# A change to a kernel

A Trainium2 kernel in Tile. Each change is traced through the code before it is run; then its result is given, and at the end why.

## The inputs

The reference program's inputs, by name, type and shape:

~~~text
x: float32 [16, 1024, 128]
adj: float32 [16, 1024, 1024]
nodemask: int32 [16, 1024]
L0_gnn_Wv: float32 [128, 128]
L0_gnn_bv: float32 [128]
L0_gnn_Wk: float32 [128, 128]
L0_gnn_bk: float32 [128]
L0_gnn_Wq: float32 [128, 128]
L0_gnn_bq: float32 [128]
L0_gnn_Wo: float32 [128, 128]
L0_gnn_bo: float32 [128]
L1_gnn_Wr1: float32 [128, 128]
L1_gnn_Wx1: float32 [128, 128]
L1_gnn_b1: float32 [128]
L1_gnn_g1: float32 [128]
L1_gnn_be1: float32 [128]
L1_gnn_Wr2: float32 [128, 128]
L1_gnn_Wx2: float32 [128, 128]
L1_gnn_b2: float32 [128]
L1_gnn_g2: float32 [128]
L1_gnn_be2: float32 [128]
L1_gnn_Wr3: float32 [128, 128]
L1_gnn_Wx3: float32 [128, 128]
L1_gnn_b3: float32 [128]
L1_gnn_g3: float32 [128]
L1_gnn_be3: float32 [128]
L1_gnn_Wl: float32 [384, 128]
L1_gnn_bl: float32 [128]
~~~

## The kernel

This version passes the check below. Parts that the changes do not touch are left out, as marked.

~~~python
from contextlib import ExitStack
import concourse.bass as bass
import concourse.tile as tile
from concourse import mybir
from concourse._compat import with_exitstack
F32 = mybir.dt.float32
BF = mybir.dt.bfloat16
H16 = mybir.dt.float16
I32 = mybir.dt.int32
AF = mybir.ActivationFunctionType
OP = mybir.AluOpType
AX = mybir.AxisListType
P = 128
# ... lines 14 to 20 left out
S = 2 * P
ITER = 7
# ... lines 23 to 26 left out
GROUP = 4
# ... lines 28 to 34 left out
def _advance(gen, n=1):
    for _ in range(n):
# ... lines 37 to 39 left out
class Clock:
    def __init__(self):
        self.now, self.queue = 0, []
    def later(self, n, fn):
        self.queue.append((self.now + n, fn))
# ... lines 45 to 50 left out
    def _run(self, is_due):
        due = sorted((q for q in self.queue if is_due(q[0])), key=lambda q: q[0])
        self.queue = [q for q in self.queue if not is_due(q[0])]
        for _, fn in due:
            fn()
class Dilation:
    def __init__(self, tc, adj, accT, ones, jp, identf, pool, psum, rows, rows_psum, clock):
# ... lines 58 to 71 left out
        self.after = const("d_after", [P, P], BF)
        nc.vector.tensor_scalar(self.after, jp, 0.0, None, op0=OP.is_lt)
        nc.vector.scalar_tensor_tensor(self.after, self.identb, BIG, self.after, op0=OP.mult, op1=OP.add)
# ... lines 75 to 78 left out
        self.half = const("d_half", [P, 1], BF)
        nc.vector.memset(self.half, 0.5)
        self.one_k = const("d_one_k", [P, 1])
        nc.vector.memset(self.one_k, -ONE_K)
        ii = const("d_ii", [P, S], I32)
        nc.gpsimd.iota(ii, pattern=[[1, S]], base=1, channel_multiplier=0)
        self.iota = const("d_iota", [P, S], H16)
# ... lines 86 to 96 left out
        self.neghalf = const("d_neghalf", [P, 1], BF)
        nc.vector.memset(self.neghalf, -0.5)
# ... lines 99 to 106 left out
        self.code = const("d_code", [P, B, S], H16)
# ... lines 108 to 184 left out
    def sort(self, b0):
        nc = self.nc
        small = lambda name, shape, dtype=F32: self.pool.tile(shape, dtype, name=name)
        both = slice(b0, b0 + 2)
        away = self.away[b0 // 2 % 2]
# ... lines 190 to 213 left out
        nc.vector.tensor_add(pos, pos, special)
        yield
        nc.vector.tensor_add(rank[:, :, 1, :], rank[:, :, 1, :], core)
        for i in range(2):
            nc.vector.tensor_sub(tmp, rank[:, :, i, :], pos)
            nc.vector.tensor_mul(tmp, tmp, kind[:, :, i, :])
            nc.vector.tensor_add(pos, pos, tmp)
            yield
        nc.vector.tensor_copy(self.slot[:, both, :], pos)
        nc.vector.tensor_add(tmp, kind[:, :, 0, :], kind[:, :, 1, :])
        pick = small("pick", [P, 2, NB])
        nc.vector.scalar_tensor_tensor(pick, pos, 1.0, tmp, op0=OP.add, op1=OP.mult)
        self.pick[b0] = pick
        yield
    def gather(self, b):
        nc = self.nc
        used = self.used[:, b:b + 1]
        onehot = self.pool.tile([P, NB, S], H16, name="onehot", bufs=1)
        for k in range(NB):
            nc.vector.tensor_scalar(onehot[:, k, :], self.iota, self.pick[b - b % 2][:, b % 2, k:k + 1], None, op0=OP.is_equal)
            if k % 2:
                yield
        pi = self.bank([P, 1], F32)
        for k in range(NB):
            nc.tensor.matmul(pi, onehot[:, k, :P], self.node16[:, k:k + 1], start=(k == 0), stop=(k == NB - 1))
        yield
        row = self.pool.tile([P, 1], I32, name="row")
        nc.vector.tensor_scalar(row, pi, float(b * N), None, op0=OP.add)
        rows = self.pool.tile([P, N], F32, name="rows", bufs=1)
        nc.gpsimd.indirect_dma_start(out=rows, out_offset=None, in_=self.adj.rearrange("b n m -> (b n) m"),
                                     in_offset=bass.IndirectOffsetOnAxis(ap=row[:, 0:1], axis=0))
        yield
        left = self.pool.tile([P, N], H16, name="left", bufs=1)
        nc.vector.tensor_tensor_scan(left[:, ::-1], rows[:, ::-1], rows[:, ::-1], 0.0, op0=OP.add, op1=OP.bypass)
        yield
        codes = self.pool.tile([P, N], H16, name="codes", bufs=1)
        nc.vector.scalar_tensor_tensor(codes, rows, 1023.0, left, op0=OP.mult, op1=OP.add)
        yield
        pt = self.bank([P, NB, P], H16)
        for k in range(NB):
            nc.tensor.transpose(pt[:, k, :], codes[:, k * P:(k + 1) * P], self.identh)
        yield
        turned = self.pool.tile([P, NB, P], H16, name="turned", bufs=1)
        for h in range(2):
            nc.scalar.activation(turned[:, 4 * h:4 * h + 4, :], pt[:, 4 * h:4 * h + 4, :], AF.Copy)
            yield
        pq = self.bank([P, S], F32)
        for k in range(NB):
            nc.tensor.matmul(pq, turned[:, k, :], onehot[:, k, :], start=(k == 0), stop=(k == NB - 1))
        yield
        dg = self.pool.tile([P, P], BF, name="dg")
        nc.vector.scalar_tensor_tensor(dg, pq[:, :P], used, self.identf, op0=OP.mult, op1=OP.mult,
                                       accum_out=self.dcode[:, b:b + 1])
        nc.vector.tensor_scalar(self.own[:, b, :], dg, 512.0, None, op0=OP.is_gt)
        nc.vector.scalar_tensor_tensor(self.code[:, b, :P], pq[:, :P], used, self.up, op0=OP.mult, op1=OP.mult)
        nc.scalar.activation(self.code[:, b, P:], pq[:, P:], AF.Copy, scale=used)
        yield
    def solve(self, b0, b1):
        nc = self.nc
        G, start = b1 - b0, b0
        small = lambda name, bufs=1: self.pool.tile([P, B], F32, name=name, bufs=bufs)[:, :G]
        base, even, past, skip, mid, half = (small(f"s{i}") for i in range(6))
        theta, hit = (self.pool.tile([P, GROUP], H16, name=n, bufs=1) for n in ("theta", "hit"))
        theta, hit = theta[:, :G], hit[:, :G]
        nc.vector.tensor_scalar(base, self.dcode[:, b0:b1], 0.5, -511.75, op0=OP.mult, op1=OP.add)
        y = base
        def thresholds(y):
            nc.vector.tensor_scalar(half, y, ROUND, ROUND, op0=OP.add, op1=OP.subtract)
            nc.vector.tensor_tensor(even, y, half, op=OP.is_lt)
            nc.vector.tensor_scalar(past, y, 5.0, 8192.0, op0=OP.is_lt, op1=OP.mult)
            yield
            nc.vector.scalar_tensor_tensor(skip, y, 5.0, even, op0=OP.is_gt, op1=OP.mult)
            nc.vector.scalar_tensor_tensor(mid, y, 0.5, past, op0=OP.is_gt, op1=OP.mult)
            nc.vector.scalar_tensor_tensor(theta, skip, 1023.5, mid, op0=OP.add, op1=OP.add)
            nc.vector.scalar_tensor_tensor(hit, half, 1024.0, past, op0=OP.add, op1=OP.add)
        def masks(b0, b1, width):
            G = b1 - b0
            m1, m2 = (self.pool.tile([P, GROUP, P] if width == P else [P, 1, width], BF, name=f"{n}_{width}",
                                     bufs=1 if width == P else 2)[:, :G] for n in ("m1", "m2"))
            code = self.code[:, b0:b1, :width]
# ... lines 294 to 322 stand in the diff
        yield from thresholds(y)
        yield
        thl, htl, um1, u = (small(f"t{i}") for i in range(4))
        nc.vector.tensor_scalar(um1, used, -4.0 * BIG, 5.0 * BIG - 1024.0, op0=OP.mult, op1=OP.add)
        nc.vector.tensor_add(thl, theta, um1)
        nc.vector.scalar_tensor_tensor(htl, half, BIG + 1.0, past, op0=OP.add, op1=OP.add)
        nc.vector.tensor_scalar(u, self.dcode[:, b0:b1], -1023.0, None, op0=OP.add)
        nc.vector.tensor_scalar(um1, self.dcode[:, b0:b1], -1024.0, None, op0=OP.add)
        slots = self.pool.tile([P, 2], F32, name="slots", bufs=1)
# ... lines 332 to 365 stand in the diff
            rd = self.pool.tile([P, 2], F32, name="rd")
            nc.vector.tensor_scalar(rd[:, 0:1], kd, 1.0, None, op0=OP.max)
            nc.vector.reciprocal(rd[:, 1:2], rd[:, 0:1])
# ... lines 369 to 375 stand in the diff
            nc.scalar.activation(self.accT[:, b, :], pt, AF.Copy)
            yield
    def verdict(self, nodemask, keep, recips):
        nc = self.nc
        good = self.pool.tile([P, 9], F32, name="good", bufs=1)
        nm = self.pool.tile([P, P], I32, name="nm", bufs=1)
        nc.sync.dma_start(nm, nodemask.rearrange("b (k i) -> (b k) i", i=P))
        yield
        wide = lambda: self.pool.tile([P, P], F32, name="wide", bufs=2)
        flat = lambda t: t.rearrange("p a b -> p (a b)")
        w = wide()
        nc.vector.tensor_add(w, flat(self.deg), flat(self.zeros))
        nc.vector.tensor_scalar(w, w, float(N), None, op0=OP.subtract)
        v = wide()
        nc.vector.tensor_mul(v, w, w)
        nc.vector.tensor_scalar(v, v, 0.25, None, op0=OP.is_lt)
        nc.vector.tensor_reduce(good[:, 0:1], v, axis=AX.X, op=OP.min)
        yield
        w = wide()
        nc.vector.tensor_scalar(w, flat(self.odd), 0.5, None, op0=OP.is_lt)
        v = wide()
        nc.vector.tensor_scalar(v, flat(self.diagonal), 0.5, None, op0=OP.is_gt)
        nc.vector.tensor_mul(w, w, v)
        nc.vector.tensor_reduce(good[:, 1:2], w, axis=AX.X, op=OP.min)
        yield
        for i, (src, limit, op) in enumerate(((self.sizes[:, :, 0], P + 0.5, OP.is_lt),
                                              (self.sizes[:, :, 1], S + 0.5, OP.is_lt), (self.moved, 0.5, OP.is_lt))):
            w = wide()
            nc.vector.tensor_scalar(w[:, :B], src, limit, None, op0=op)
            nc.vector.tensor_reduce(good[:, 2 + i:3 + i], w[:, :B], axis=AX.X, op=OP.min)
            yield
        w = wide()
        nc.vector.tensor_scalar(w, nm, 0.0, None, op0=OP.not_equal)
        v = wide()
        nc.vector.tensor_scalar(v, nm, 1.0, None, op0=OP.is_equal)
        nc.vector.tensor_mul(w, w, v)
        nc.vector.tensor_reduce(good[:, 5:6], w, axis=AX.X, op=OP.min)
        yield
        w = wide()
        nc.vector.tensor_scalar(w, flat(recips), 1e-37, None, op0=OP.is_gt)
        v = wide()
        nc.vector.tensor_scalar(v, flat(recips), 2.0, None, op0=OP.is_lt)
        nc.vector.tensor_mul(w, w, v)
        nc.vector.tensor_reduce(good[:, 6:7], w, axis=AX.X, op=OP.min)
        nc.vector.tensor_reduce(good[:, 7:8], good[:, 0:7], axis=AX.X, op=OP.min)
        bad = self.pool.tile([P, 1], BF, name="bad", bufs=1)
        nc.vector.tensor_scalar(bad, good[:, 7:8], -1.0, 1.0, op0=OP.mult, op1=OP.add)
        yield
        pb = self.bank([P, 1], F32)
        nc.tensor.matmul(pb, self.onesb, bad, start=True, stop=True)
        yield
        self.flag = keep.tile([P, 1], I32, name="flag")
        nc.vector.tensor_copy(self.flag, pb)
        yield
@with_exitstack
def gnn_kernel(ctx: ExitStack, tc: tile.TileContext, a, out):
    nc = tc.nc
    with tc.tile_pool(name="verdict", bufs=1) as vp:
        flag = fast(tc, a, out, vp)
        bad = nc.values_load(flag[0:1, 0:1])
    tc.strict_bb_all_engine_barrier()
    with tc.If(bad > 0):
        general(tc, a, out)
@with_exitstack
def fast(ctx: ExitStack, tc: tile.TileContext, a, out, vp):
    nc = tc.nc
    x_in, adj = a["x"], a["adj"]
    ctx.enter_context(tc.manual_schedule())
    consts = ctx.enter_context(tc.tile_pool(name="consts", bufs=1))
    dram = ctx.enter_context(tc.tile_pool(name="dram", bufs=1, space=bass.MemoryType.DRAM))
    x2_d = [dram.tile([N, XW], F32, name=f"x2_d{b}") for b in range(B)]
    jp = consts.tile([P, P], I32, name="jp")
    nc.gpsimd.iota(jp, pattern=[[1, P]], base=0, channel_multiplier=-1)
    identf = consts.tile([P, P], F32, name="identf")
    nc.vector.tensor_scalar(identf, jp, 0.0, None, op0=OP.is_equal)
    eps = consts.tile([P, 1], F32, name="eps")
    nc.vector.memset(eps, EPS)
    full = consts.tile([P, P], BF, name="full")
    nc.vector.memset(full, 1.0)
    def apart(d, own, *others):
# ... lines 456 to 550 left out
    with ExitStack() as s1:
        att = s1.enter_context(tc.tile_pool(name="att", bufs=2))
        aps = s1.enter_context(tc.tile_pool(name="aps", bufs=2, space=PSUM))
# ... lines 554 to 561 left out
        def project(b):
            xt = X[b]
            hn = att.tile([P, NB, D], F32, name="hn", bufs=1)
            hT = att.tile([P, N], F32, name="hT", bufs=1)
            at = dict(name="pm", bufs=1) if b else dict(name="ps", bufs=2)
            ln = att.tile([P, 2, NB // 2, 2], F32, name="ln")
            engine = nc.gpsimd if b else nc.vector
            yield from moments(xt, att, ln[:, 0], ln[:, 1], engine)
            yield from normalize(engine, hn, xt, ln[:, 0], ln[:, 1])
            yield from transposed(hn, hT, lambda: aps, at["name"], at["bufs"])
            Q[b] = att.tile([P, N], F32, name="qT")
            K[b] = att.tile([P, N], F32, name="kT")
            vT = att.tile([P, N], F32, name="hn", bufs=1)
            V[b] = att.tile([P, NB, D + 1], F32, name="vw")
            nc.vector.memset(V[b][:, :, D], 1.0)
            for w, bias, o in ((wq, bq, Q[b]), (wk, bk, K[b]), (wv, bv, vT)):
                if o is vT:
                    at = dict(name="pm", bufs=1)
                for g in range(2):
                    pp = aps.tile([P, 512], F32, **at)
                    nc.tensor.matmul(pp, w, hT[:, 512 * g:512 * g + 512], start=True, stop=True)
                    later(1, lambda g=g, pp=pp, bias=bias, o=o: nc.scalar.activation(
                        o[:, 512 * g:512 * g + 512], pp, AF.Relu, bias=bias))
                    yield
            for g in range(2):
                pp = aps.tile([P, 4, P], F32, **at)
                for k in range(4):
                    j = 4 * g + k
                    nc.tensor.matmul(pp[:, k, :], vT[:, j * P:(j + 1) * P], wo, start=True, stop=True)
                later(1, lambda g=g, pp=pp: nc.vector.tensor_add(V[b][:, 4 * g:4 * g + 4, :D], pp,
                                                                 bo[:, None, :].to_broadcast([P, 4, P])))
                yield
        def norms_of_x2(b, small):
            halves = lambda c: X[b][:, :, c].rearrange("p (a t) -> p a t", t=2)
            yield from moments(X[b], small, halves(D + 1), halves(D + 2))
        def scores(b, g, k):
            p = aps.tile([P, 512], F32, name="ps")
            c = slice(512 * g, 512 * g + 512)
            nc.tensor.matmul(p, K[b][:, k * P:(k + 1) * P], Q[b][:, c], start=True, stop=True)
            e = att.tile([P, 512], F32, name="e", bufs=16)
            later(1, lambda: nc.scalar.activation(e, p, AF.Exp))
            later(2, lambda: nc.vector.tensor_mul(e, e, AB_[b][:, k, c]))
            return e
        pairs = {}
        def values(b, g, E, i, part):
            q = 4 * g + i
            if q % 2 == 0 and part == 0:
                pairs[b] = aps.tile([P, 2, D + 1], F32, name="po")
            po = pairs[b]
            for k in range(2 * part, 2 * part + 2):
                nc.tensor.matmul(po[:, q % 2, :], E[k][:, i * P:(i + 1) * P], V[b][:, k, :], start=(k == 0),
                                 stop=(k == NB - 1))
            if part < 3 or q % 2 == 0:
                return
            o = att.tile([P, 2, D], F32, name="o")
            rec = recips[:, b, q - 1:q + 1]
            x = X[b][:, q - 1:q + 1, :D]
            later(1, lambda: nc.vector.reciprocal(rec, po[:, :, D]))
            for h in range(2):
                later(2 + h, lambda h=h: nc.scalar.activation(o[:, h, :], po[:, h, :D], AF.Relu, scale=rec[:, h:h + 1]))
            later(5, lambda: nc.vector.tensor_add(x, x, o))
        def store(b):
            for k in range(NB):
                scatter(x2_d[b], dil.slot[:, b, k:k + 1], X[b][:, k, :], f"x2_{b}")
                yield
            X.pop(b)
        every = lambda first, n, by: [first + by * j for j in range(n)]
        AT_PROJECT = [m + every(m[4] + 4, 4, 1) + every(m[4] + 12, 10, 3)
                      for m in ([1, 9, 14, 15, 16], [0, 1, 3, 5, 6])]
        AT_LOAD = every(1, 2 * NB, 3)
        AT_BOUND = [[0] + [first + 3 * (j // 2) + j % 2 for j in range(2 * NB)] for first in (9, 3)]
        AT_MIRRORS = ([20, 23, 29, 33, 35, 39, 42, 44], [13, 16, 19, 22, 25, 29, 33, 41])
        AT_SORT = [27, 29, 31, 32, 33, 35, 36]
        AT_GATHER = ([37, 38, 39, 41, 44, 45, 51, 55, 59, 60, 61, 65, 66],
                     [68, 69, 70, 71, 74, 75, 81, 85, 89, 90, 91, 93, 94])
        AT_NORMS = ([30, 57, 67, 68, 71], [42, 44, 58, 67, 70])
        AT_STORE = every(75, NB, 2)
        LAST_NORMS, LAST_STORE = [42, 44, 46, 48, 50], every(54, NB, 2)
        agenda = []
        gathering = {}
# ... lines 642 to 648 stand in the diff
                late = lambda ticks: [TICKS // 2 + t // 2 for t in ticks]
                plan(values0, start, [3, 6, 9, 12])
            else:
                late = lambda ticks: ticks
            plan(dil.bound(i), start, late(AT_BOUND[odd]))
            plan(dil.mirrors(i), start, late(AT_MIRRORS[odd]))
            if i + 1 < B:
                plan(project(i + 1), start, late(AT_PROJECT[odd]))
                plan(load_adj(i + 1), start, late(AT_LOAD))
            if odd:
                plan(dil.sort(i - 1), start, AT_SORT)
                for b, ticks in zip((i - 1, i), AT_GATHER):
                    gathering[b] = dil.gather(b)
                    plan(gathering[b], start, ticks)
            if i:
                last = i == B - 1
                plan(norms_of_x2(i - 1, att), start, LAST_NORMS if last else AT_NORMS[odd])
                plan(store(i - 1), start, LAST_STORE if last else AT_STORE)
            for b0, b1, t0, t1 in GROUPS:
                if t0 // TICKS == i:
                    n = solve_pieces(b0, b1)
                    plan(dil.solve(b0, b1), 0, [t0 + j * (t1 - t0) // n for j in range(n)])
        AB_ = {}
        def load_adj(b):
            g = dil.load(b)
            next(g)
            AB_[b] = dil.A[b][0]
            yield
            yield from g
        load_x(0)
        first = load_adj(0)
        _advance(first, 4)
        wq, wk, wv, wo = (load_const("w_" + n, [P, P], a[n]) for n in ("L0_gnn_Wq", "L0_gnn_Wk", "L0_gnn_Wv", "L0_gnn_Wo"))
        bq, bk, bv = (column("L0_gnn_b" + n) for n in "qkv")
        bo = row_all("L0_gnn_bo")
        load_x(1)
        some = att.tile([P, 4 * P], F32, name="e", bufs=16)
        nc.gpsimd.memset(some, 1.0)
        idle = aps.tile([P, 4 * P], F32, name="pm", bufs=1)
        for _ in range(6):
            nc.tensor.matmul(idle, identf, some, start=True, stop=True)
        values0 = project(0)
        for _ in range(5 + 4 + 2 + 4):
            next(values0)
            clock.tick()
        clock.flush()
        _advance(first, 2)
        prev = None
        tick = 0
        def pace():
            nonlocal tick
            clock.tick()
            for gen, ticks in agenda:
                while ticks and ticks[0] <= tick:
                    ticks.pop(0)
                    _advance(gen)
            tick += 1
        def step(i):
            nonlocal prev
            plan_step(i)
            for g in range(2):
                E = []
                for k in range(NB):
                    E.append(scores(i, g, k))
                    if i == 0 and g == 0:
                        _advance(first, 2)
                    pace()
                    for h in range(2):
                        if prev:
                            values(*prev, k // 2, k % 2 * 2 + h)
                        pace()
                prev = (i, g, E)
        XT = {}
        def load_x2(b):
            XT[b] = xpool.tile([P, NB, XW], F32, name="xt")
            nc.sync.dma_start(XT[b], x2_d[b].rearrange("(k p) d -> p k d", p=P))
        for i in range(B):
            if i + 2 < B:
                load_x(i + 2)
            if i == B - 1:
# ... lines 729 to 748 left out
        def enter(b):
# ... lines 750 to 754 left out
            def parts():
                yield from normalize(nc.vector if b < 2 else nc.gpsimd, hn, xt, halves(D + 1), halves(D + 2))
                yield from transposed(hn, hT, lambda: ps, "pt", 2)
# ... lines 758 to 775 left out
    def last_of_dilation():
        for part in range(13 - gather_left, 13):
            next(gathering[B - 1])
            for _ in range(1 + GATHER_IDLE.get(part, 0)):
                yield
        yield from dil.solve(LAST, B)
    def last_stores():
        yield from norms_of_x2(B - 1, work)
        yield from store(B - 1)
# ... lines 785 to 794 left out
    def flags(b0):
        group = slice(b0, b0 + GROUP)
        t = mark_of[b0 // GROUP % 2]
# ... lines 798 to 897 left out
    def batchnorm(k, weights):
# ... lines 899 to 904 left out
        for i, w in enumerate(weights):
            t = few.tile([P, P], F32, name=f"ws{i}", bufs=2)
            nc.scalar.activation(t, w, AF.Copy, scale=m[:, 4:5])
            scaled.append(t)
# ... lines 909 to 930 left out
    with tc.tile_pool(name="ps1", bufs=2, space=PSUM, reuse_waits="tile") as ps:
        for _ in H[0][1]:
# ... lines 933 to 939 left out
        def beside1():
# ... lines 941 to 947 left out
            if tick // 8 in (2, 5, 8) and tick % 8 < 5:
                if tick % 8 == 0:
                    marking.append(flags(GROUP * (tick // 24)))
# ... lines 951 to 971 left out
        marking.append(flags(LAST))
# ... lines 973 to 981 left out
    with big:
# ... lines 983 to 1014 left out
        with tc.tile_pool(name="w3", bufs=3, reuse_waits="tile") as own:
# ... lines 1016 to 1035 left out
            def scatter_rows(b, y):
                for k in range(NB):
                    waiting.append((ticks3 + 2, lambda k=k: scatter(y_d[b], nodes[:, b, k:k + 1], y[:, k, :], f"y_{b}")))
# ... lines 1039 to 1056 left out
            for _ in turn(*prev):
# ... lines 1058 to 1082 left out
        def final(b, h):
            first = [final_half(h, g) for g in range(2)] if b == order[0] else None
            for g in range(2):
                pz = first[g] if first else final_half(h, g)
                nc.tensor.matmul(pz, full, bias, start=False, stop=True)
                half = rows_z(b)[:, 4 * g:4 * g + 4, :]
                add(half, half, pz)
                if b in STAY:
                    for k in range(4 * g, 4 * g + 4):
                        waiting.append((ticks3 + 3, lambda k=k: scatter_out(b, k)))
# ... lines 1093 to 1121 left out
def general(ctx: ExitStack, tc: tile.TileContext, a, out):
# ... lines 1123 to 1129 left out
    adjT_d = [[dram.tile([P, NB, 512], F32, name=f"adjT_d{b}_{h}") for h in range(2)] for b in range(B)]
# ... lines 1131 to 1186 left out
    with ExitStack() as s1:
# ... lines 1188 to 1191 left out
        aps = s1.enter_context(tc.tile_pool(name="aps", bufs=2, space=bass.MemoryType.PSUM))
# ... lines 1193 to 1299 left out
        def attention():
# ... lines 1301 to 1308 left out
            for b in range(B):
# ... lines 1310 to 1314 left out
                yield from layernorm_T(xt, hn, hT, att, aps, "pm")
# ... lines 1316 to 1332 left out
                E, S = {}, {}
                def scores(q):
# ... lines 1335 to 1339 left out
                    for g in range(2):
# ... lines 1341 to 1343 left out
                        ps.append(p)
# ... lines 1345 to 1357 left out
                    E[q], S[q] = lg, m
                def values(q):
                    lg, m = E.pop(q), S.pop(q)
# ... lines 1361 to 1381 left out
                for q in range(NB + 1):
                    if q < NB:
                        yield from scores(q)
                    if q:
                        yield from values(q - 1)
# ... lines 1387 to 1391 left out
        for i, _ in enumerate(dilation()):
# ... lines 1393 to 1397 left out
    with ExitStack() as s2:
# ... lines 1399 to 1448 left out
        with ExitStack() as s3:
# ... lines 1450 to 1466 left out
            for b in range(B):
# ... lines 1468 to 1472 left out
                for _ in layernorm_T(xt, hn, hT, r1, psw, "pm"):
# ... lines 1474 to 1593 left out
def kernel(**inputs):
    import numpy as np
    import concourse.bacc as bacc
    from concourse.bass_utils import run_bass_kernel_spmd
# ... lines 1598 to 1609 left out
~~~

## The check

Each version is built for the chip and then run in the instruction-level simulator with its race detector on. The run must end, and the outputs must be finite and agree with the reference within bounds. A version can fail by a data race, a semaphore race, a deadlock, NaN or inf, wrong values, a read of memory that it has not written, or a refusal by the build. The simulator fills memory that was never written with NaN and refuses most reads of bytes that still belong to an earlier tile. Tile gives a tile its slot at its first write; tiles of one tag take their slots in the order in which the code first writes them, while other ready work may be reordered; a deadlock over slots is found when the kernel is built.

## Change 1, to the kernel above

~~~diff
--- before.py
+++ after.py
@@ -294,29 +294,34 @@
             for m, t, op in ((m1, theta, OP.is_gt), (m2, hit, OP.is_equal)):
                 t = t[:, b0 - start:b1 - start, None].to_broadcast([P, G, width])
                 nc.vector.tensor_tensor(m, code, t, op=op)
+                yield m
+        def removed(b):
+            m, m2 = masks(b, b + 1, S)
+            nc.vector.tensor_sub(m, m, m2)
+            return m
+        def idle(n):
+            for _ in range(n):
                 yield
-            return m1, m2
         for it in range(ITER):
             nc.vector.tensor_scalar(past, y, 5.0, 8192.0, op0=OP.is_lt, op1=OP.mult)
             nc.vector.tensor_add(skip, y, past)
             nc.vector.tensor_scalar(hit, skip, ROUND, ROUND - 1024.0, op0=OP.add, op1=OP.subtract)
-            yield
             nc.vector.scalar_tensor_tensor(even, skip, 1024.0, hit, op0=OP.add, op1=OP.is_lt)
             nc.vector.scalar_tensor_tensor(theta, even, 1023.5, past, op0=OP.add, op1=OP.add)
             yield
-            m1, m2 = yield from masks(b0, b1, P)
-            yield
-            yield
+            m = []
+            for t in masks(b0, b1, P):
+                m.append(t)
+                yield
+            yield from idle(4)
             py = self.bank([P, B], F32, own=True)
             for g in range(G):
-                nc.tensor.matmul(py[:, g:g + 1], m1[:, g, :], self.half, start=True, stop=False)
-                nc.tensor.matmul(py[:, g:g + 1], m2[:, g, :], self.neghalf, start=False, stop=True)
-            yield
-            yield
+                nc.tensor.matmul(py[:, g:g + 1], m[0][:, g, :], self.half, start=True, stop=False)
+                nc.tensor.matmul(py[:, g:g + 1], m[1][:, g, :], self.neghalf, start=False, stop=True)
+            yield from idle(2)
             new = small("y", 2)
             nc.vector.tensor_add(new, base, py[:, :G])
             last, y = y, new
-            yield
         used = self.used[:, b0:b1]
         nc.vector.tensor_tensor(half, last, y, op=OP.not_equal)
         nc.vector.tensor_mul(self.moved[:, b0:b1], half, used)
@@ -332,34 +337,30 @@
         nc.vector.tensor_scalar(slots[:, 0:1], self.node[:, 0:1], 0.0, None, op0=OP.add)
         nc.vector.tensor_scalar(slots[:, 1:2], self.node[:, 0:1], float(P), None, op0=OP.add)
         yield
+        m = removed(b0)
+        yield from idle(4)
         for b in range(b0, b1):
             g = b - b0
-            m, m2 = yield from masks(b, b + 1, S)
-            nc.vector.tensor_sub(m, m, m2)
-            yield
-            yield
             po = self.bank([P, 2 + 2 * P], F32, own=True)
             for s in range(2):
                 nc.tensor.matmul(po[:, s:s + 1], m[:, 0, s * P:(s + 1) * P], self.half, start=True, stop=True)
             pl = po[:, 2:2 + P]
             nc.tensor.matmul(pl, m[:, 0, :P], self.after, start=True, stop=False)
             nc.tensor.matmul(pl, self.own[:, b, :], self.after, start=False, stop=True)
-            yield
+            yield from idle(2)
             valid = self.pool.tile([P, 2], F32, name="valid")
             nc.vector.tensor_scalar(valid, slots, self.sizes[:, b, 1:2], None, op0=OP.is_lt)
             nc.vector.tensor_sub(valid[:, 0:1], valid[:, 0:1], self.used[:, b:b + 1])
             nc.vector.scalar_tensor_tensor(self.ones[:, b, :], po[:, :2], 0.25, valid, op0=OP.is_lt, op1=OP.mult)
             low, l2 = (self.pool.tile([P, P], BF, name=f"low{i}") for i in range(2))
             nc.vector.tensor_scalar(low, pl, um1[:, g:g + 1], thl[:, g:g + 1], op0=OP.add, op1=OP.is_gt)
-            yield
             nc.vector.tensor_scalar(l2, pl, u[:, g:g + 1], htl[:, g:g + 1], op0=OP.add, op1=OP.is_equal)
             nc.vector.tensor_sub(low, low, l2)
-            yield
-            yield
+            yield from idle(4)
             pa = po[:, 2 + P:]
             nc.tensor.matmul(pa, low, self.identb, start=True, stop=False)
             nc.tensor.matmul(pa, self.identb, low, start=False, stop=True)
-            yield
+            yield from idle(2)
             acc = self.pool.tile([P, P], F32, name="acc")
             kd = self.kept_deg[:, b:b + 1]
             nc.vector.scalar_tensor_tensor(acc, pa, 1.0, self.onesf, op0=OP.min, op1=OP.mult, accum_out=kd)
@@ -369,7 +370,8 @@
             nc.vector.tensor_scalar(acc, acc, rd[:, 1:2], None, op0=OP.mult)
             nc.vector.scalar_tensor_tensor(acc, self.identf, self.ones[:, b, 0:1], acc, op0=OP.mult, op1=OP.add)
             yield
-            yield
+            m = removed(b + 1) if b + 1 < b1 else None
+            yield from idle(3)
             pt = self.bank([P, P], F32, own=True)
             nc.tensor.transpose(pt, acc, self.identf)
             yield
@@ -642,7 +644,7 @@
         def plan(gen, start, ticks):
             agenda.append((gen, [start + t for t in ticks]))
         def solve_pieces(b0, b1):
-            return 9 * ITER + 3 + 13 * (b1 - b0)
+            return 9 * ITER + 6 + 14 * (b1 - b0)
         def plan_step(i):
             start, odd = i * TICKS, i % 2
             if i == 0:
~~~

### Trace

1. The hunks, in order.
 - Hunk 1 (294): `masks` becomes a generator that yields each mask. `removed(b)` and `idle(n)` are new. The `ITER` loop is repaced, touching `m1_128`/`m2_128` (one buffer each), `hit`, `theta`, the own bank `py`, and `y`.
 - Hunk 2 (332): the first `removed(b0)` is hoisted before the per-graph loop. Pauses around `po`, `low` and `pa` change. Tags are `m1_256`/`m2_256` (two buffers), `low0`, `low1`.
 - Hunk 3 (369): `removed(b + 1)` is issued after graph b's `acc`, with `idle(3)` before the transpose.
 - Hunk 4 (642): `solve_pieces` goes from `9 * ITER + 3 + 13 * (b1 - b0)` to `9 * ITER + 6 + 14 * (b1 - b0)`.

2. Does `m, m2 = masks(b, b + 1, S)` unpack properly? The loop over `(m1, theta, ...)` and `(m2, hit, ...)` yields exactly two tiles, and the third request ends the generator. Both compares are therefore traced before `tensor_sub(m, m, m2)`. `removed` has no yield, so it is a plain function returning a tile. In the `ITER` loop `m` collects `m[0]` = m1 and `m[1]` = m2, and the matmuls use them with `self.half` and `self.neghalf` as before. Names and order agree.

3. Shapes. For width S = 256 the tile is [P, 1, 256] and `[:, :G]` has G = 1. The slice `t[:, b0 - start:b1 - start, None]` uses the parameters of `masks`, so for b = b0 + 1 it is 1:2. `start` is the outer first graph. The broadcast is [P, 1, 256], matching `code`. No operand kind is new; the compares and the subtraction stay on VectorE.

4. Could the hoisted masks see changed thresholds? `thresholds(y)` writes `theta` and `hit` last, and the printed lines between there and the graph loop write `thl, htl, um1, u` and `slots`. Nothing rewrites `theta` or `hit` inside the graph loop, so `removed(b + 1)` reads final thresholds. `self.code[:, b + 1]` is no newer a demand than the `ITER` loop's `self.code[:, b0:b1, :P]`, and `gather` writes both column halves in the same piece.

5. Slots of `m1_256`. First trip: the hoisted call takes slot 0. The matmuls into `po` read it. After `acc`, `removed(b0 + 1)` takes slot 1. Middle trip: `removed(b0 + 2)` takes slot 0 again, whose last readers are graph b0's `po` matmuls, issued long before and independent of this write. Last trip: `b + 1 < b1` is false, so `m` is None and is not used again. There is no cycle here; the VectorE chain and PE reads point one way in code order.

6. PSUM. `po` is allocated once per graph as before, with 258 fp32 columns = 1032 bytes, within one 2 KiB bank. The Trainium skill's PSUM page says a first matmul clears bits over the whole bank in the quadrants written. The column groups `po[:, s]`, `pl` and `pa` are opened and closed in sequence as in the old order, so no open group loses bits. `py` likewise closes each column's pair before the next. These lines did not move relative to one another.

7. Removed pauses inside the `ITER` loop and between `low` and `l2` are tracing points, not waits. Tile still records the data dependencies, so `even` reading `hit` and `l2` feeding the subtraction remain ordered.

8. Does the new piece count match the generator? The old count first. Per iteration: after `hit` 1, after `theta` 1, masks 2, then 2, then 2, then 1 = 9. Afterwards: `thresholds` 1, the plain yield 1, after `slots` 1 = 3. Per graph: masks 2, after the subtraction 2, after `pl` 1, after `low` 1, after `l2` 2, after `pa` 1, after `acc` 2, after the transpose 1, after `accT` 1 = 13. The old formula is exact.

9. New count. Per iteration: after `theta` 1, masks 2, `idle(4)` 4, `idle(2)` 2 = 9. After the iterations: 3 as before, plus `idle(4)` after `removed(b0)` = 7. Per graph: 2 + 4 + 2, after `acc` 1, `idle(3)` 3, after the transpose 1, after `accT` 1 = 14. The generator has 63 + 7 + 14G yields; the formula gives 63 + 6 + 14G. With G = 4 (`GROUP`) that is 126 yields against 125 planned advances.

10. What does one missing advance lose? Advance k runs up to yield k. Advance 125 stops at the yield after `nc.tensor.transpose(pt, acc, self.identf)` of graph b1 − 1. The segment left is `nc.scalar.activation(self.accT[:, b, :], pt, AF.Copy)`. So `accT` of the last graph in each group planned from `GROUPS` is not written by that plan.

11. Does something else finish the generator? `plan(dil.solve(b0, b1), 0, [t0 + j * (t1 - t0) // n for j in range(n)])` passes an anonymous generator, held only in `agenda`. `pace` advances once per listed tick: `while ticks and ticks[0] <= tick`. Lines 37 to 39 and 729 to 748 are left out, so a final drain cannot be excluded outright. The printed lines argue against a full one: `gathering[B - 1]` sits in the same `agenda`, yet `last_of_dilation` still calls `next(gathering[B - 1])` for its `gather_left` parts, which an exhausted generator could not serve. Other plans are exact too: `gather` has 13 yields and 13 ticks, and `store` has `NB` of each.

12. The group `LAST` to `B` is driven by `yield from dil.solve(LAST, B)`, which runs to exhaustion, so its `accT` is complete. Only planned groups lose their last graph.

13. Consequence. `accT` is the solve's product, the scaled adjacency for the later layers. Its allocation and readers are among lines left out. With no printed earlier write, the slice for graph b1 − 1 stays unwritten and a later matmul reads it. In the simulator those bytes are NaN; a prior memset would instead make finite wrong values.

14. Forecast. The mask pipelining closes at the two buffers and the fixed thresholds. The piece count is short by one on every schedule, dropping the last `accT` copy of each planned group. The likeliest first failure is a read of `accT` bytes never written. The remaining doubt is the unseen end of the agenda.

Verdict before the run: it reads memory that it has not written, or goes out of bounds (chance of passing: 13 in 100).

### Result

The version read memory that it had not written, or went out of bounds.

~~~text
RuntimeError: Attempt to read data for sbuf tensor accT_89 (id: 10) accessed memory that's uninitialized
~~~

## Trying a fix

Steps 9 and 10 of the trace hold: 126 yields meet 125 planned advances at G = 4. The tensor `accT_89` in the message is the `accT` whose last copy in each planned group is never traced; its id 10 plays no part. The `6` must be `7`.

~~~diff
--- before.py
+++ after.py
@@ -645,5 +645,5 @@
             agenda.append((gen, [start + t for t in ticks]))
         def solve_pieces(b0, b1):
-            return 9 * ITER + 6 + 14 * (b1 - b0)
+            return 9 * ITER + 7 + 14 * (b1 - b0)
         def plan_step(i):
             start, odd = i * TICKS, i % 2
~~~

With the constant at 7, the plan has 63 + 7 + 14G advances, 126 for four graphs, so the final `accT` copy is traced between the same `t0` and `t1`. The pauses stay as the change set them. Ticks within a group shift slightly, which could reorder tile first writes against other plans in lines left out, but the masks and banks leave no visible cycle. A pass is likely. Chance of passing: 92 in 100.

The patched version passed the check.

The pass confirms that the one missing advance was the fault. The patched version was not run on a chip. The patch cures the fault by tracing the last `accT` copy. It keeps every line of the change but the constant; the planned ticks shift slightly. "The `6` must be `7`" is too strong: `idle(3)` in place of `idle(4)` after `m = removed(b0)` would also match 125.

## Why change 1 failed

The rule comes from the code: the kernel is traced by Python generators, and a piece that is never advanced emits no instructions. Before the change, `solve_pieces` equalled the generator's yields exactly, so the last advance reached the last copy. A chip would be harmed too (not run): the copy is absent from the program, so later layers would use whatever those SBUF bytes hold.

The trace in hindsight. The cause was reached: steps 9 and 10 decided it, and they hold, as does the old count in step 8.

Step 11 rested partly on left-out lines, arguing from `next(gathering[B - 1])` that no full drain exists; the result settles that nothing finished the copy before the read. Step 12 says `dil.solve(LAST, B)` runs to exhaustion, but the driver of `last_of_dilation` is not printed. Step 13 left open whether `accT` was written earlier; the message settles that the read reached bytes that were not.

To carry over. When a change adds, removes or moves yields in a generator that is advanced a fixed number of times, by a formula or by a list of ticks, recount every yield against that number, including a pause hoisted before the loop, and see which instruction the last advance reaches.
